# A change to a kernel

A Trainium2 kernel in raw Bass. Each change is traced through the code before it is run; then its result is given, and at the end why.

## The inputs

From the reference program:

~~~python
kernel_name = 'mk_recurrent_d1_jaxref_r8_95ae8a'
_drawn_inputs = setup_inputs
def setup_inputs(seed: int=0):
    np.random.seed(seed)
    _w = jnp.asarray
    def _L0_attn_setup():
        import jax, jax.numpy as jnp
        import numpy as np
        D_MODEL, N_HEADS, LATENT, ROPE = (512, 128, 64, 64)
        HEAD_DIM = D_MODEL // N_HEADS
        B, S = (2, 128)
        key = jax.random.key(seed)
        ks = jax.random.split(key, 9)
        def w(k, i, o):
            return jax.random.normal(k, (i, o), dtype=jnp.float32) * (1.0 / np.sqrt(i))
        return {'x': jax.random.normal(ks[0], (B, S, D_MODEL), dtype=jnp.float32), 'Wq_down': w(ks[1], D_MODEL, LATENT), 'Wq_up': w(ks[2], LATENT, N_HEADS * HEAD_DIM), 'Wq_rope': w(ks[3], D_MODEL, N_HEADS * ROPE), 'Wkv_down': w(ks[4], D_MODEL, LATENT), 'Wk_up': w(ks[5], LATENT, N_HEADS * HEAD_DIM), 'Wv_up': w(ks[6], LATENT, N_HEADS * HEAD_DIM), 'Wk_rope': w(ks[7], D_MODEL, ROPE), 'Wo': w(ks[8], N_HEADS * HEAD_DIM, D_MODEL)}
    _L0_attn_in = _L0_attn_setup()
    def _L0_ffn_setup():
        import jax, jax.numpy as jnp
        import numpy as np
        LORA_SCALING = 1.0 / 2.0
        def _qlora_linear(x, wq, A, B):
            w = jnp.tile(wq, (1, 4))
            base = x @ w.T
            lora = x @ A.T @ B.T
            return base + lora * LORA_SCALING
        key = jax.random.key(seed)
        ks = jax.random.split(key, 10)
        d, h, r = (512, 1376, 2)
        return {'x': jax.random.normal(ks[0], (16, 1, d), dtype=jnp.float32), 'w1q': jax.random.normal(ks[1], (h, d // 4), dtype=jnp.float32) * 0.02, 'a1': jax.random.normal(ks[2], (r, d), dtype=jnp.float32) * 0.02, 'b1': jax.random.normal(ks[3], (h, r), dtype=jnp.float32) * 0.02, 'w3q': jax.random.normal(ks[4], (h, d // 4), dtype=jnp.float32) * 0.02, 'a3': jax.random.normal(ks[5], (r, d), dtype=jnp.float32) * 0.02, 'b3': jax.random.normal(ks[6], (h, r), dtype=jnp.float32) * 0.02, 'w2q': jax.random.normal(ks[7], (d, h // 4), dtype=jnp.float32) * 0.02, 'a2': jax.random.normal(ks[8], (r, h), dtype=jnp.float32) * 0.02, 'b2': jax.random.normal(ks[9], (d, r), dtype=jnp.float32) * 0.02}
    _L0_ffn_in = _L0_ffn_setup()
    _d = {'L0_attn_x': _L0_attn_in['x'], 'L0_attn_Wq_down': _L0_attn_in['Wq_down'], 'L0_attn_Wq_up': _L0_attn_in['Wq_up'], 'L0_attn_Wq_rope': _L0_attn_in['Wq_rope'], 'L0_attn_Wkv_down': _L0_attn_in['Wkv_down'], 'L0_attn_Wk_up': _L0_attn_in['Wk_up'], 'L0_attn_Wv_up': _L0_attn_in['Wv_up'], 'L0_attn_Wk_rope': _L0_attn_in['Wk_rope'], 'L0_attn_Wo': _L0_attn_in['Wo'], 'L0_ffn_w1q': _L0_ffn_in['w1q'], 'L0_ffn_a1': _L0_ffn_in['a1'], 'L0_ffn_b1': _L0_ffn_in['b1'], 'L0_ffn_w3q': _L0_ffn_in['w3q'], 'L0_ffn_a3': _L0_ffn_in['a3'], 'L0_ffn_b3': _L0_ffn_in['b3'], 'L0_ffn_w2q': _L0_ffn_in['w2q'], 'L0_ffn_a2': _L0_ffn_in['a2'], 'L0_ffn_b2': _L0_ffn_in['b2']}
    _x0 = _d['L0_attn_x']
    _d['L0_attn_x'] = jax.random.normal(jax.random.fold_in(jax.random.key(seed), 1), (8, 256, 512), dtype=_x0.dtype)
    del _x0
    return _d
def setup_inputs(seed=0):
    import zlib
    import numpy as np
    out = dict(_drawn_inputs(seed))
    spreads = {}
    factors = {}
    for name, (base, spread) in spreads.items():
        noise = np.random.default_rng([zlib.crc32(name.encode()), seed]).standard_normal(out[name].shape)
        drawn = base * np.exp(spread * noise) if base else spread * noise
        out[name] = jnp.asarray(drawn.astype(out[name].dtype))
    for name, factor in factors.items():
        out[name] = (out[name] * factor).astype(out[name].dtype)
    return out
~~~

## The kernel

This version passes the check below. Parts that the changes do not touch are left out, as marked.

~~~python
import concourse.bass as bass
from concourse import mybir
from contextlib import ExitStack
F32 = mybir.dt.float32
F32R = mybir.dt.float32r
ALU = mybir.AluOpType
ACT = mybir.ActivationFunctionType
AX = mybir.AxisListType
B, S, D = 8, 256, 512
T = B * S
H, HD, LAT, ROPE = 128, 4, 64, 64
KD = D // 128
GH = 16
G = H // GH
SH = 4
NS = GH // SH
NT = G * B
# ... lines 18 to 22 left out
CH = 512
NC = T // CH
EPS = 1e-5
def hold(eng, passed, semaphore, value):
    eng.wait_ge(semaphore, value)
    eng.sem_inc(passed, 1)
# ... lines 29 to 31 left out
def over_chunks(eng, body):
    body(0)
    with eng.Fori(1, NC) as c:
        body(c)
def over_chunks_more(eng, body):
    body(0, True)
    with eng.Fori(1, NC - 1) as c:
        body(c, True)
    body(NC - 1, False)
def load_attention(sp, o_dram, num, den, c, nd_loaded):
    for kt in range(KD):
        for n, dst in enumerate((num, den)):
            sp.dma_start(dst[:, kt, :],
                         o_dram[2 * kt:2 * kt + 2, :, bass.ds(c * CH, CH)]
                         .rearrange("g (j r) n -> (g j) r n", j=SH)[:, 16 * n:16 * n + 16, :]).then_inc(nd_loaded, 16)
def attn_ffn_layer(nc, x, wq_down, wq_up, wq_rope, wkv_down, wk_up, wv_up, wk_rope, wo,
                   w1qT, a1T, b1T, w3qT, a3T, b3T, w2qT, a2T, b2T, out):
    v_dram = nc.dram_tensor("v_scratch", [T, H * HD], F32, kind="Internal").ap()
    o_dram = nc.dram_tensor("o_scratch", [G, 128, T], F32, kind="Internal").ap()
# ... lines 51 to 53 left out
    with top:
        def sb(ctx, name, shape, dt=F32):
            return ctx.enter_context(nc.sbuf_tensor(name, shape, dt))
        def sem(name):
            return top.enter_context(nc.semaphore(name))
        xh = sb(top, "xh", [128, KD, T], F32R)
        xl = sb(top, "xl", [128, KD, T], F32R)
        passed = sem("passed")
        attn = ExitStack()
        with attn:
            cT = sb(attn, "cT", [128, T])
            krh = sb(attn, "krh", [128, T], F32R)
            krlh = sb(attn, "krlh", [128, T], F32R)
            w_stage = sb(attn, "w_stage", [128, NS, KD, SH * ROPE])
            wh = sb(attn, "wh", [128, NS, KD, SH * ROPE], F32R)
            wl = sb(attn, "wl", [128, NS, KD, SH * ROPE], F32R)
# ... lines 70 to 83 stand in the diff
        x_in = sb(ctx, "x_in", [128, T // 128, D])
        xn = sb(ctx, "xn", [128, NTL, D])
        stats = sb(ctx, "stats", [128, NTL, 6])
        mv = sb(ctx, "mv", [128, NTL, 2])
# ... lines 88 to 94 left out
        cc = sb(ctx, "cc", [128, CH])
        vs = sb(ctx, "vs", [128, NTL, H * HD])
        tp = [ctx.enter_context(nc.psum_tensor(f"tp{i}", [128, 512], F32)) for i in range(2)]
        cp = ctx.enter_context(nc.psum_tensor("cp", [128, CH], F32))
        kp = ctx.enter_context(nc.psum_tensor("kp", [128, CH], F32))
# ... lines 100 to 117 left out
        krh_done = sem("krh_done")
        krl_done = sem("krl_done")
# ... lines 120 to 122 left out
        def chunks(eng, body, loaded=None):
            body(0, True)
            if loaded is not None:
                for n in range(1, NC):
                    eng.wait_ge(loaded[n], 16)
            with eng.Fori(1, NC) as c:
                body(c, False)
        block = ctx.enter_context(nc.Block())
        @block.sync
        def _(sp):
# ... lines 133 to 142 left out
            sp.dma_start(up_all[0:64, :, 0:64], wq_up.rearrange("p (g n) -> p g n", g=G)).then_inc(up_loaded, 16)
            sp.dma_start(up_all[64:128, :, 64:128], wk_up.rearrange("p (g n) -> p g n", g=G)).then_inc(up_loaded, 16)
            for s in range(NS):
                sp.dma_start(w_stage[:, s], wq_rope[0, s].rearrange("p (k n) -> p k n", k=KD)).then_inc(w_staged[s], 16)
            def chunk(c):
                hold(sp, passed, vs_ready, (c + 1) * NTL)
                sp.dma_start(v_dram[bass.ds(c * CH, CH), :].rearrange("(n p) d -> p n d", p=128),
                             vs[:, :, :]).then_inc(v_stored, 16)
            over_chunks(sp, chunk)
# ... lines 152 to 154 left out
        def _(pool):
            nc.gpsimd.memset(ident[:, :], 0.0).then_inc(zeroed, 1)
            nc.gpsimd.memset(up_all[:, :, :], 0.0).then_inc(zeroed, 1)
            pool.wait_ge(zeroed, 2)
# ... lines 159 to 169 stand in the diff
            nc.scalar.activation(wsh[:, :, :], ws[:, :, :], ACT.Copy).then_inc(ws_hi, 1)
            def body(c, first):
                act.wait_ge(var_ready, c + 1)
                nc.scalar.activation(std[:, :], var[:, :], ACT.Sqrt).then_inc(std_ready, 1)
                for i in range(NTL):
                    act.wait_ge(transposed, c * NTL + i + 1)
                    nc.scalar.activation(xh[:, :, bass.ds(c * CH + i * 128, 128)],
                                         tp[i % 2][:, :].rearrange("p (k n) -> p k n", k=KD),
                                         ACT.Copy).then_inc(xh_done, 1)
                act.wait_ge(c_done, c + 1)
                wait(act, v_done, c * NTL)
# ... lines 181 to 186 stand in the diff
                    act.wait_ge(v_done, c * NTL + i + 1)
                    if i == 0:
                        wait(act, v_stored, 16 * c)
                    nc.scalar.activation(vs[:, i, :], vp[i % 2][:, :], ACT.Copy).then_inc(vs_ready, 1)
            chunks(act, body)
        @block.vector
        def _(dve):
            def body(c, first):
                steps = [0]
                def link(ins):
                    steps[0] += 1
                    ins.then_inc(dve_step, 1)
                    hold(dve, passed, dve_step, c * 7 + steps[0])
                for i in range(NTL):
                    last = nc.vector.bn_stats(stats[:, i, :], x_in[:, bass.ds(c * NTL + i, 1), :].rearrange("p a d -> p (a d)"))
                link(last)
                for i in range(NTL):
                    last = nc.vector.bn_aggr(mv[:, i, :], stats[:, i, :])
                link(last)
# ... lines 206 to 213 left out
                for i in range(NTL):
                    nc.vector.tensor_scalar(xn[:, i, :], x_in[:, bass.ds(c * NTL + i, 1), :].rearrange("p a d -> p (a d)"),
                                            mv[:, i, 0:1], rs[:, 3, i:i + 1], ALU.subtract, ALU.mult).then_inc(xn_ready, 1)
                for i in range(NTL):
                    dve.wait_ge(xh_done, c * NTL + i + 1)
                    xs = bass.ds(c * CH + i * 128, 128)
                    nc.vector.tensor_tensor(xl[:, :, xs], tp[i % 2][:, :].rearrange("p (k n) -> p k n", k=KD),
                                            xh[:, :, xs], ALU.subtract).then_inc(xl_done, 1)
                if first:
                    dve.wait_ge(ws_hi, 1)
                    nc.vector.tensor_tensor(wsl[:, :, :], ws[:, :, :], wsh[:, :, :], ALU.subtract).then_inc(ws_ready, 1)
                dve.wait_ge(krh_done, c + 1)
                nc.vector.tensor_tensor(krlh[0:64, bass.ds(c * CH, CH)], kp[0:64, :],
                                        krh[0:64, bass.ds(c * CH, CH)], ALU.subtract).then_inc(krl_done, 1)
            dve.wait_ge(x_loaded[0], 16)
            chunks(dve, body, x_loaded)
        @block.tensor
        def _(pe):
            pe.wait_ge(ident_ready, 1)
            pe.wait_ge(small_loaded, 80)
            def chunk(c):
                for i in range(NTL):
# ... lines 236 to 240 left out
                    for k in range(KD):
                        last = nc.tensor.transpose(tp[i % 2][:, k * 128:(k + 1) * 128],
                                                   xn[:, i, k * 128:(k + 1) * 128], ident[:, :])
                    last.then_inc(transposed, 1)
                pe.wait_ge(xl_done, (c + 1) * NTL)
                pe.wait_ge(ws_ready, 1)
                xs = bass.ds(c * CH, CH)
                wait(pe, cc_ready, c)
                for dst, lo, done in ((cp, 0, c_done), (kp, 128, kr_done)):
                    if lo:
                        wait(pe, krl_done, 2 * c)
                    for k in range(KD):
                        for n, (w, xx) in enumerate(((wsh, xh), (wsh, xl), (wsl, xh))):
                            last = nc.tensor.matmul(dst[:, :], w[:, k, lo:lo + 128], xx[:, k, xs],
                                                    start=(k == 0 and n == 0), stop=(k == KD - 1 and n == 2))
                    last.then_inc(done, 1)
                pe.wait_ge(cc_ready, c + 1)
                for i in range(NTL):
                    if i < 2:
                        wait(pe, vs_ready, c * NTL)
                    else:
                        pe.wait_ge(vs_ready, c * NTL + i - 1)
# ... lines 263 to 270 stand in the diff
        slot1 = sb(ctx, "slot1", [128, NS, SH, S], F32R)
        slot2 = sb(ctx, "slot2", [128, NS, SH, S], F32R)
        k1 = sb(ctx, "k1", [128, NS, S], F32R)
        k2 = sb(ctx, "k2", [128, NS, S], F32R)
        content = sb(ctx, "content", [128, 3, S], F32R)
# ... lines 276 to 280 left out
        mrow = sb(ctx, "mrow", [SH * 2, NS, 128], F32R)
        o_sb = sb(ctx, "o_sb", [128, S])
        st = ctx.enter_context(nc.psum_tensor("st", [128, 2, SH, S], F32))
        sx = ctx.enter_context(nc.psum_tensor("sx", [128, 2, 512], F32))
# ... lines 285 to 292 stand in the diff
        ql_done = sem("ql_done")
        s2_done = sem("s2_done")
        k_ready = sem("k_ready")
        content_done = sem("content_done")
# ... lines 297 to 312 left out
        def iterations(eng, body):
            body(0, True, False, True)
            with eng.Fori(1, NT - 1) as t:
                body(t, False, False, True)
            body(NT - 1, False, False, False)
            body(NT, False, True, False)
        block = ctx.enter_context(nc.Block())
        @block.sync
        def _(sp):
            def load_content(tt, s):
                hold(sp, passed, ct_hi, tt + 1)
                hold(sp, passed, ct_lo, 2 * (tt + 1))
                hold(sp, passed, ct_copy, tt + 1)
                sp.dma_start(k1[64:KC, s, :].bitcast(F32),
                             content[64 + 16 * s:80 + 16 * s, :, :].bitcast(F32)).then_inc(ct_in[s], 16)
                for j in range(SH):
                    r = 64 + 12 * j
                    sp.dma_start(slot1[r:r + 12, s, j, :].bitcast(F32),
                                 content[16 * s + 4 * j:16 * s + 4 * j + 4, :, :].bitcast(F32)).then_inc(ct_in[s], 16)
            def load_v(tt, par):
                g, b = tt // B, tt % B
                sp.dma_start(v_it[:, bass.ds(par, 1), :, :].rearrange("p a k n -> p (a k) n"),
                             v_dram[bass.ds(b * S, S), bass.ds(g * (GH * HD), GH * HD)]
                             .rearrange("(k p) n -> p k n", p=128)).then_inc(v_loaded, 16)
            def store_o(tt):
                hold(sp, passed, o_evac, tt + 1)
                sp.dma_start(o_dram[bass.ds(tt // B, 1), :, bass.ds((tt % B) * S, S)]
                             .rearrange("a p n -> (a p) n"), o_sb[:, :]).then_inc(o_stored, 16)
            def max_row(tt, s, v):
                hold(sp, passed, mrow_ready, v + 1)
                sp.dma_start(slot1[112:113, s, :, :].bitcast(F32),
                             mrow[:, s, :].bitcast(F32)).then_inc(mrow_in[s], 16)
            def body(t, first, stage):
                for s in range(NS):
                    u = t * NS + s
                    if not first or s >= 2:
                        max_row(t, (s + 2) % NS, u - 2)
                    if not first or s >= 3:
                        hold(sp, passed, st_done, u * 2 - 4)
                    if s < NS - 1:
                        load_content(t, s + 1)
                    else:
                        load_content(t + 1, 0)
                        hold(sp, passed, vx_ready, t * NS + 1)
                        load_v(t + 1, (t + 1) % 2)
                        if not first:
                            store_o(t - 1)
                    if stage is not None:
# ... lines 361 to 367 stand in the diff
            with sp.Fori(1, B) as b:
                body(b, False, None)
            with sp.Fori(1, G - 1) as g:
                body(g * B, False, g)
                with sp.Fori(1, B) as b:
                    body(g * B + b, False, None)
            with sp.Fori((G - 1) * B, NT - 1) as t:
                body(t, False, None)
            t = NT - 1
            for s in range(NS):
                u = t * NS + s
                max_row(t, (s + 2) % NS, u - 2)
                if s < NS - 1:
                    hold(sp, passed, st_done, u * 2 - 4)
                    load_content(t, s + 1)
                else:
                    store_o(t - 1)
            for s in range(2):
                max_row(NT, (s + 2) % NS, NT * NS + s - 2)
            store_o(NT - 1)
# ... lines 388 to 402 stand in the diff
                nc.gpsimd.tensor_copy(up[:, :], up_all[:, bass.ds(g, 1), :].rearrange("p a n -> p (a n)")).then_inc(up_ready, 1)
            def body(t, b, first, refill_g):
                if refill_g is not None:
                    hold(pool, passed, content_done, t + 1)
                    copy_up(refill_g)
                bs = bass.ds(b * S, S)
                for s in range(NS):
                    u = t * NS + s
                    if not first:
                        hold(pool, passed, st_done, u * 2 - 6)
                    nc.gpsimd.tensor_copy(k1[0:64, s, :], krh[0:64, bs]).then_inc(k_ready, 1)
                    nc.gpsimd.tensor_copy(k2[:, s, :], krlh[:, bs]).then_inc(k_ready, 1)
                    if not first:
                        hold(pool, passed, av_done, u - 3)
                    if s == 0:
                        hold(pool, passed, v_loaded, 16 * (t + 1))
                    nc.gpsimd.tensor_copy(
                        vx[:, s, :, :, 4 * s:4 * s + 4],
                        v_it[:, bass.ds(t % 2, 1)].rearrange("p a k (j r) -> p (a k) j r", j=SH)
                        [:, :, :, 4 * s:4 * s + 4]).then_inc(vx_ready, 1)
# ... lines 423 to 436 stand in the diff
                body(b, b, False, None)
            body(B - 1, B - 1, False, 1)
            with pool.Fori(1, G - 1) as g:
                with pool.Fori(0, B - 1) as b:
                    body(g * B + b, b, False, None)
                body(g * B + (B - 1), B - 1, False, g + 1)
            with pool.Fori(0, B - 1) as b:
                body(b + (G - 1) * B, b, False, None)
            t = NT - 1
            for s in range(NS):
                u = t * NS + s
                hold(pool, passed, st_done, u * 2 - 6)
                nc.gpsimd.tensor_copy(k1[0:64, s, :], krh[0:64, (B - 1) * S:B * S]).then_inc(k_ready, 1)
                nc.gpsimd.tensor_copy(k2[:, s, :], krlh[:, (B - 1) * S:B * S]).then_inc(k_ready, 1)
                hold(pool, passed, av_done, u - 3)
                if s == 0:
                    hold(pool, passed, v_loaded, 16 * (t + 1))
                nc.gpsimd.tensor_copy(
                    vx[:, s, :, :, 4 * s:4 * s + 4],
                    v_it[:, t % 2].rearrange("p k (j r) -> p k j r", j=SH)[:, :, :, 4 * s:4 * s + 4]).then_inc(vx_ready, 1)
        @block.scalar
        def _(act):
            def content_hi(tt):
# ... lines 460 to 466 stand in the diff
                    if s == NS - 1 and not first:
                        act.wait_ge(av_done, t * NS)
                        act.wait_ge(o_stored, 16 * t)
                        nc.scalar.activation(o_sb[:, :], ob[:, 0, :], ACT.Copy).then_inc(o_evac, 1)
                    for kt in range(2):
                        if has_v:
                            v = u - 3
                            act.wait_ge(st_done, 2 * v + kt + 1)
                            if kt == 0 and not (first and s == 3):
                                act.wait_ge(av_done, v)
                            nc.scalar.activation(probs[:, kt], st[:, kt], ACT.Exp, scale=SCALE).then_inc(exp_done, 1)
                        if s == NS - 1 and kt == 0 and more:
                            for n in range(NS):
                                act.wait_ge(ct_in[n], 80 * (t + 1))
                            content_hi(t + 1)
                    if not last:
                        act.wait_ge(proj_done, u + 1)
                        if not first:
                            act.wait_ge(st_done, u * 2 - 6)
# ... lines 486 to 494 stand in the diff
        @block.vector
        def _(dve):
            def content_lo(tt):
                dve.wait_ge(ct_hi, tt + 1)
                for lo, piece in ((0, 1), (64, 2)):
                    nc.vector.tensor_tensor(content[lo:lo + 64, piece, :], ob[lo:lo + 64, 1, :],
                                            content[lo:lo + 64, 0, :], ALU.subtract).then_inc(ct_lo, 1)
            def body(t, first, last, more):
                for s in range(NS if not last else 2):
                    u = t * NS + s
                    if not first or s >= 2:
                        sv = (s + 2) % NS
                        dve.wait_ge(mt_done, u - 1)
                        nc.vector.tensor_copy(mrow[:, sv, :], sx[0:SH * 2, 0, 0:128]).then_inc(mrow_ready, 1)
                    if (not first or s >= 1) and not (last and s >= 1):
                        dve.wait_ge(qh_done, 2 * u)
                        sv = (s + 3) % NS
                        nc.vector.tensor_copy(slot2[0:64, sv, :, :], slot1[0:64, sv, :, :]).then_inc(s2_done, 1)
                    if (not first or s >= 1) and not (last and s >= 1):
                        v, sv = u - 1, (s + 3) % NS
                        for j in range(SH):
                            if j == 2 and s == NS - 1 and more:
                                content_lo(t + 1)
                            dve.wait_ge(smax_done, v * SH + j + 1)
                            nc.vector.tensor_reduce(mx[:, sv, 2 * j:2 * j + 2],
                                                    sx[:, j % 2, :].rearrange("p (a k) -> p a k", a=2),
                                                    axis=AX.X, op=ALU.max).then_inc(max_done, 1)
                    if not last:
                        for e in range(2):
# ... lines 524 to 529 stand in the diff
        def _(pe):
            def content_product(tt):
                pe.wait_ge(up_ready, tt // B + 1)
                nc.tensor.matmul(ob[:, 1, :], up[:, :], cT[:, bass.ds((tt % B) * S, S)],
                                 start=True, stop=True).then_inc(content_done, 1)
            def transpose_max(s, v):
                pe.wait_ge(max_done, v * SH + SH)
                nc.tensor.transpose(sx[0:SH * 2, 0, 0:128], mx[:, s, :], ident[:, :]).then_inc(mt_done, 1)
            def scores(s, v, first, between=None):
                pe.wait_ge(ql_done, 2 * v + 2)
                pe.wait_ge(s2_done, v + 1)
                for kt in range(2):
                    ks = slice(kt * 128, kt * 128 + 128)
                    if not first:
                        pe.wait_ge(exp_done, 2 * v - 1 + kt)
                    for n, (kk, q, rows) in enumerate(((k1, slot1, KC + 1), (k2, slot2, 128))):
                        for hf in range(2):
                            last = nc.tensor.matmul(st[:, kt, 2 * hf:2 * hf + 2, :], kk[0:rows, s, ks],
                                                    q[0:rows, s, 2 * hf:2 * hf + 2, :],
                                                    start=(n == 0), stop=(n == 1))
                    last.then_inc(st_done, 1)
                    if kt == 0 and between is not None:
                        transpose_max(*between)
            def row_scores(s, v, j, first):
                if j >= 2 or not first:
                    pe.wait_ge(max_done, v * SH + j - 1)
                for qt in range(2):
                    last = nc.tensor.matmul(sx[:, j % 2, qt * S:(qt + 1) * S],
                                            slot1[0:KC, s, j, qt * 128:qt * 128 + 128], k1[0:KC, s, :],
                                            start=True, stop=True)
                last.then_inc(smax_done, 1)
            def project(t, s, bs):
                for p in range(2):
                    for k in range(KD):
                        for n, (w, xx) in enumerate(((wh, xh), (wh, xl), (wl, xh))):
                            last = nc.tensor.matmul(pj[:, p, :], w[:, s, k, 128 * p:128 * p + 128], xx[:, k, bs],
                                                    start=(k == 0 and n == 0), stop=(k == KD - 1 and n == 2))
                last.then_inc(proj_done, 1)
            def values(s, v):
                for kt in range(2):
                    for j in range(SH):
                        last = nc.tensor.matmul(ob[32 * j:32 * j + 32, 0, :], vx[:, s, kt, j, :], probs[:, kt, j, :],
                                                start=(s == 0 and kt == 0), stop=(s == NS - 1 and kt == 1),
                                                tile_position=(0, 32 * j))
                last.then_inc(av_done, 1)
            def body(t, first, last, more):
                bs = bass.ds((t % B) * S, S)
                for s in range(NS if not last else 3):
                    u = t * NS + s
                    has_v3 = not first or s >= 3
                    has_v1 = (not first or s >= 1) and not (last and s >= 1)
                    s3, s1 = (s + 1) % NS, (s + 3) % NS
                    if has_v3:
# ... lines 583 to 585 left out
                        scores(s3, v, first, ((s + 2) % NS, u - 2) if not last or s < 2 else None)
                    elif first and s == 2:
                        transpose_max(0, 0)
                    if s == NS - 1:
                        if not first:
                            pe.wait_ge(o_evac, t)
                        if more:
                            content_product(t + 1)
                    if has_v1:
                        v = u - 1
                        tv = t if s >= 1 else t - 1
                        pe.wait_ge(qh_done, 2 * v + 2)
                        pe.wait_ge(ct_in[s1], 80 * (tv + 1))
                        pe.wait_ge(k_ready, 2 * v + 2)
                        if not (first and s == 1):
                            pe.wait_ge(mrow_ready, v)
                        row_scores(s1, v, 0, first and s == 1)
                        row_scores(s1, v, 1, first and s == 1)
                    if not last:
                        pe.wait_ge(w_ready, (t // B) * NS + s + 1)
                        if not (first and s == 0):
# ... lines 607 to 611 left out
                    if has_v3:
                        v = u - 3
                        pe.wait_ge(exp_done, 2 * v + 2)
                        pe.wait_ge(vx_ready, v + 1)
                        if s == NS - 1 and more:
                            pe.wait_ge(ct_lo, 2 * (t + 2))
                        values(s3, v)
            pe.wait_ge(init_done, 7)
            content_product(0)
            pe.wait_ge(ct_lo, 2)
            iterations(pe, body)
def finish(nc, sb, sem, passed, x_tok, xh, xl, o_dram, wo, w1qT, a1T, b1T, w3qT, a3T, b3T, w2qT, a2T, b2T, out_tok):
    ctx = ExitStack()
    with ctx:
        NR = len(FR)
# ... lines 627 to 638 left out
        num = sb(ctx, "num", [128, KD, CH])
        den = sb(ctx, "den", [128, KD, CH])
        nd_loaded = sem("nd_loaded")
        recip = sem("recip_done")
        setup_ffn(nc, sb, sem, passed, xh, xl, wo, w1qT, a1T, b1T, w3qT, a3T, b3T, w2qT, a2T, b2T,
                  w13h, w13l, w2h, w2l, woh, wol, b13, lr, sh, sl, a2, b2, o_dram, num, den, nd_loaded, recip)
        ffn_and_output(nc, sb, sem, passed, x_tok, xh, xl, o_dram, w13h, w13l, w2h, w2l, woh, wol, b13, lr, sh, sl,
                       a2, b2, num, den, nd_loaded, recip, out_tok)
def setup_ffn(nc, sb, sem, passed, xh, xl, wo, w1qT, a1T, b1T, w3qT, a3T, b3T, w2qT, a2T, b2T,
              w13h, w13l, w2h, w2l, woh, wol, b13, lr, sh, sl, a2, b2, o_dram, num, den, nd_loaded, recip):
# ... lines 649 to 651 left out
    with ctx:
# ... lines 653 to 663 left out
        sp_ = ctx.enter_context(nc.psum_tensor("sump", [128, CH], F32))
        lp = ctx.enter_context(nc.psum_tensor("lp", [96, CH], F32))
# ... lines 666 to 708 left out
        def _(pool):
# ... lines 710 to 723 left out
            nc.gpsimd.tensor_tensor(wol[:, :, :], rawo[:, :, :], woh[:, :, :], ALU.subtract).then_inc(lo, 1)
        @block.scalar
        def _(act):
            act.wait_ge(eye, 1)
            nc.scalar.activation(oner[:, :], one[:, :], ACT.Copy).then_inc(la_hi, 1)
            act.wait_ge(la_ready, 3)
            nc.scalar.activation(lah[:, :, :], la[:, :, :], ACT.Copy).then_inc(la_hi, 1)
            def b_hi_part(hf):
                act.wait_ge(loaded[4], 96 * (hf + 1))
                nc.scalar.activation(b13[:, :, hf * FH:(hf + 1) * FH], rawb[:, :, :], ACT.Copy).then_inc(b_hi, 1)
            act.wait_ge(loaded[1], 32)
            nc.scalar.activation(w13h[:, :, :], raw13[:, :, :], ACT.Copy).then_inc(hi, 1)
            def chunk(c):
                cs = bass.ds(c * CH, CH)
                act.wait_ge(sum_done, c + 1)
                nc.scalar.activation(sh[:, cs], sp_[:, :], ACT.Copy).then_inc(sh_done, 1)
                act.wait_ge(lp_done, c + 1)
                wait(act, lr_done, c)
                nc.scalar.activation(lr[0:64, cs], lp[0:64, :], ACT.Copy, scale=0.5)
                nc.scalar.activation(lrt[64:96, :], lp[64:96, :], ACT.Copy, scale=0.5).then_inc(lrh_done, 1)
# ... lines 744 to 747 left out
            nc.scalar.activation(woh[:, :, :], rawo[:, :, :], ACT.Copy).then_inc(hi, 1)
# ... lines 749 to 754 left out
        def _(dve):
            dve.wait_ge(la_hi, 2)
            nc.vector.tensor_tensor(lal[:, :, :], la[:, :, :], lah[:, :, :], ALU.subtract).then_inc(la_split, 1)
            dve.wait_ge(hi, 1)
            nc.vector.tensor_tensor(w13l[:, :, :], raw13[:, :, :], w13h[:, :, :], ALU.subtract).then_inc(lo, 1)
            def chunk(c):
                cs = bass.ds(c * CH, CH)
                dve.wait_ge(sh_done, c + 1)
                nc.vector.tensor_tensor(sl[:, cs], sp_[:, :], sh[:, cs], ALU.subtract).then_inc(sl_done, 1)
                dve.wait_ge(lrh_done, c + 1)
                nc.vector.scalar_tensor_tensor(out=lr[64:96, cs], in0=lp[64:96, :], scalar=0.5, in1=lrt[64:96, :],
                                               op0=ALU.mult, op1=ALU.subtract).then_inc(lr_done, 1)
            def b_lo_part(hf):
                dve.wait_ge(b_hi, hf + 1)
                fs = slice(hf * FH, (hf + 1) * FH)
                nc.vector.tensor_tensor(b13[32:64, :, fs], rawb[32:64, :, :], b13[32:64, :, fs],
                                        ALU.subtract).then_inc(b_lo, 1)
# ... lines 772 to 786 left out
        def _(pe):
            pe.wait_ge(la_hi, 1)
            def chunk(c, first=False):
                cs = bass.ds(c * CH, CH)
                wait(pe, sl_done, c)
                for k in range(KD):
                    for xx in (xh, xl):
                        last = nc.tensor.matmul(sp_[:, :], oner[:, :], xx[:, k, cs],
                                                start=(k == 0 and xx is xh), stop=(k == KD - 1 and xx is xl))
                last.then_inc(sum_done, 1)
                if first:
                    pe.wait_ge(la_hi, 2)
                    pe.wait_ge(la_split, 1)
                wait(pe, lr_done, c)
                for k in range(KD):
                    for n, (w, xx) in enumerate(((lah, xh), (lah, xl), (lal, xh))):
                        last = nc.tensor.matmul(lp[:, :], w[:, k, :], xx[:, k, cs],
                                                start=(k == 0 and n == 0), stop=(k == KD - 1 and n == 2))
                last.then_inc(lp_done, 1)
# ... lines 806 to 808 left out
def ffn_and_output(nc, sb, sem, passed, x_tok, xh, xl, o_dram, w13h, w13l, w2h, w2l, woh, wol, b13, lr, sh, sl,
# ... lines 810 to 814 left out
    with ctx:
# ... lines 816 to 826 left out
        zp = ctx.enter_context(nc.psum_tensor("zp", [128, CH], F32))
# ... lines 828 to 850 left out
        def _(sp):
            def chunk(c, more):
                def load_xt(i):
                    sp.dma_start(xt[:, i % 2, :], x_tok[:, bass.ds(c * NI + i, 1), :]
                                 .rearrange("p a d -> p (a d)")).then_inc(xt_loaded[i % 2], 16)
                wait(sp, res_done, c * NI)
                load_xt(0)
                load_xt(1)
                if more:
                    hold(sp, passed, ol_done, (c + 1) * KD)
                    load_attention(sp, o_dram, num, den, c + 1, nd_loaded)
                for i in range(NI):
                    hold(sp, passed, res_done, c * NI + i + 1)
                    sp.dma_start(out_tok[:, bass.ds(c * NI + i, 1), :].rearrange("p a d -> p (a d)"),
                                 res[:, i % 2, :]).then_inc(stored[i % 2], 16)
                    if i + 2 < NI:
                        load_xt(i + 2)
# ... lines 868 to 871 left out
        def _(pool):
# ... lines 873 to 875 left out
            def chunk(c, more):
                for i in range(NI):
                    if more:
                        normalise(c + 1, i)
                    hold(pool, passed, xt_loaded[i % 2], 16 * (c * (NI // 2) + i // 2 + 1))
                    hold(pool, passed, prod_done, c * NI + i + 1)
                    nc.gpsimd.tensor_tensor(res[:, i % 2, :], res[:, i % 2, :], xt[:, i % 2, :], ALU.add).then_inc(res_done, 1)
# ... lines 883 to 885 left out
        def hi_part(act, c, r):
# ... lines 887 to 890 left out
            nc.scalar.activation(hh[0:n, r, :], hsum[0:n, 1, :], ACT.Copy).then_inc(hh_done, 1)
        @block.scalar
        def _(act):
            def chunk(c):
                for m in range(MT):
                    r = m // 4
                    n = FR[r]
                    act.wait_ge(gate_done, c * MT + m + 1)
                    if m >= 2:
                        act.wait_ge(hid_done, c * MT + m - 1)
                    else:
                        wait(act, hid_done, c * MT)
                    nc.scalar.activation(gate[0:n, m % 2, :], gp[m % 2][0:n, :], ACT.Silu).then_inc(silu_done, 1)
                    if 2 <= m < 2 + KD:
                        act.wait_ge(on_done, c * KD + m - 1)
                        if m == 2:
                            wait(act, a_done, c * NI)
                        nc.scalar.activation(oh[:, m - 2, :], num[:, m - 2, :], ACT.Copy).then_inc(oh_done, 1)
                    if m % 4 == 1 and m > 4:
                        hi_part(act, c, r - 1)
                hi_part(act, c, NR - 1)
                act.wait_ge(zmm_done, (c + 1) * NR)
                nc.scalar.activation(z[:, :], zp[:, :], ACT.Copy, scale=0.5).then_inc(z_ready, 1)
                for i in range(NI):
                    act.wait_ge(y_done, c * NI + i + 1)
                    if i >= 2:
                        act.wait_ge(prod_done, c * NI + i - 1)
                    else:
                        wait(act, prod_done, c * NI)
                    nc.scalar.activation(gt[:, i % 2, :], yp[i % 2][:, :], ACT.Silu).then_inc(g_done, 1)
            over_chunks(act, chunk)
        @block.vector
        def _(dve):
            def chunk(c, more):
                for m in range(MT):
# ... lines 926 to 942 left out
                    if j == 3:
                        dve.wait_ge(hh_done, c * NR + r + 1)
                        nc.vector.tensor_tensor(hl[0:n, r, :], hsum[0:n, 1, :], hh[0:n, r, :],
                                                ALU.subtract).then_inc(hl_done, 1)
                    if 3 <= m < 3 + KD:
                        dve.wait_ge(oh_done, c * KD + m - 2)
                        nc.vector.tensor_tensor(ol[:, m - 3, :], num[:, m - 3, :], oh[:, m - 3, :],
                                                ALU.subtract).then_inc(ol_done, 1)
# ... lines 951 to 965 left out
        def _(pe):
            def chunk(c):
                cs = bass.ds(c * CH, CH)
                def low_rank(r):
# ... lines 970 to 973 left out
                    for j in range(4):
                        last = nc.tensor.matmul(zp[32 * j:32 * j + 32, :], a2[0:n, r, j, :], hid[0:n, r % 2, j, :],
                                                start=(r == 0), stop=(r == NR - 1), tile_position=(0, 32 * j))
                    last.then_inc(zmm_done, 1)
                def attn_out(i):
# ... lines 979 to 982 left out
                    for k in range(KD):
                        for n, (o, w) in enumerate(((oh, woh), (oh, wol), (ol, woh))):
                            last = nc.tensor.matmul(ap[i % 2][:, :], o[:, k, i * 128:(i + 1) * 128], w[:, k, :],
                                                    start=(k == 0 and n == 0), stop=(k == KD - 1 and n == 2))
                    last.then_inc(a_done, 1)
# ... lines 988 to 1055 left out
~~~

## The check

Each version is built for the chip and then run in the instruction-level simulator with its race detector on. The run must end, and the outputs must be finite and agree with the reference within bounds. A version can fail by a data race, a semaphore race, a deadlock, NaN or inf, wrong values, a read of memory that it has not written, or a refusal by the build. The simulator fills memory that was never written with NaN and refuses most reads of bytes that still belong to an earlier tile.

## Change 1, to the kernel above

~~~diff
--- before.py
+++ after.py
@@ -70,14 +70,16 @@
             up_all = sb(attn, "up_all", [128, G, 128])
             ident = sb(attn, "ident", [128, 128])
             w_staged = [sem(f"w_staged{s}") for s in range(NS)]
+            w_hi = sem("w_hi")
+            w_ready = sem("w_ready")
             project_inputs(nc, sb, sem, passed, x_tok, wq_down, wkv_down, wk_rope, wv_up, wq_up, wk_up, v_dram,
-                           xh, xl, cT, krh, krlh, up_all, ident, w_stage, wq_rope, w_staged)
-            attention(nc, sb, sem, passed, xh, xl, cT, krh, krlh, w_stage, wh, wl, wq_rope, w_staged, up_all,
-                      ident, v_dram, o_dram)
+                           xh, xl, cT, krh, krlh, up_all, ident, w_stage, wh, wl, wq_rope, w_staged, w_hi, w_ready)
+            attention(nc, sb, sem, passed, xh, xl, cT, krh, krlh, w_stage, wh, wl, wq_rope, w_staged, w_hi,
+                      w_ready, up_all, ident, v_dram, o_dram)
         finish(nc, sb, sem, passed, x_tok, xh, xl, o_dram, wo, w1qT, a1T, b1T, w3qT, a3T, b3T, w2qT, a2T, b2T,
                out_tok)
 def project_inputs(nc, sb, sem, passed, x_tok, wq_down, wkv_down, wk_rope, wv_up, wq_up, wk_up, v_dram,
-                   xh, xl, cT, krh, krlh, up_all, ident, w_stage, wq_rope, w_staged):
+                   xh, xl, cT, krh, krlh, up_all, ident, w_stage, wh, wl, wq_rope, w_staged, w_hi, w_ready):
     NTL = CH // 128
     ctx = ExitStack()
     with ctx:
@@ -159,11 +161,11 @@
             nc.gpsimd.affine_select(out=ident[:, :], in_=ident[:, :], compare_op=ALU.not_equal, fill=1.0,
                                     base=0, pattern=[[-1, 128]], channel_multiplier=1).then_inc(ident_ready, 1)
             pool.wait_ge(ident_ready, 1)
-            def chunk(c):
-                hold(pool, passed, krh_done, c + 1)
-                nc.gpsimd.tensor_copy(krlh[64:128, bass.ds(c * CH, CH)],
-                                      krh[64:128, bass.ds(c * CH, CH)]).then_inc(krl_done, 1)
-            over_chunks(pool, chunk)
+            for s in range(NS):
+                pool.wait_ge(w_staged[s], 16)
+                nc.gpsimd.tensor_copy(wh[:, s], w_stage[:, s]).then_inc(w_hi, 1)
+                pool.wait_ge(w_hi, s + 1)
+                nc.gpsimd.tensor_tensor(wl[:, s], w_stage[:, s], wh[:, s], ALU.subtract).then_inc(w_ready, 1)
         @block.scalar
         def _(act):
             act.wait_ge(small_loaded, 80)
@@ -181,6 +183,7 @@
                 nc.scalar.activation(cc[:, :], cp[:, :], ACT.Copy).then_inc(cc_ready, 1)
                 act.wait_ge(kr_done, c + 1)
                 nc.scalar.activation(krh[:, bass.ds(c * CH, CH)], kp[:, :], ACT.Copy).then_inc(krh_done, 1)
+                nc.scalar.activation(krlh[64:128, bass.ds(c * CH, CH)], kp[64:128, :], ACT.Copy).then_inc(krl_done, 1)
                 act.wait_ge(cc_ready, c + 1)
                 nc.scalar.activation(cT[:, bass.ds(c * CH, CH)], cc[:, :], ACT.Copy)
                 for i in range(NTL):
@@ -263,8 +266,8 @@
                     nc.tensor.matmul(vp[i % 2][:, :], cc[64:128, i * 128:(i + 1) * 128], wv[64:128, :],
                                      start=True, stop=True).then_inc(v_done, 1)
             over_chunks(pe, chunk)
-def attention(nc, sb, sem, passed, xh, xl, cT, krh, krlh, w_stage, wh, wl, wq_rope, w_staged, up_all, ident,
-              v_dram, o_dram):
+def attention(nc, sb, sem, passed, xh, xl, cT, krh, krlh, w_stage, wh, wl, wq_rope, w_staged, w_hi, w_ready,
+              up_all, ident, v_dram, o_dram):
     KC = 64 + 3 * HD * SH
     ctx = ExitStack()
     with ctx:
@@ -285,8 +288,6 @@
         pj = ctx.enter_context(nc.psum_tensor("pj", [128, 2, S], F32))
         ob = ctx.enter_context(nc.psum_tensor("ob", [128, 2, S], F32))
         init_done = sem("init_done")
-        w_hi = sem("w_hi")
-        w_ready = sem("w_ready")
         up_ready = sem("up_ready")
         proj_done = sem("proj_done")
         qh_done = sem("qh_done")
@@ -361,7 +362,7 @@
                         hold(sp, passed, w_ready, stage * NS + s + 1)
                         sp.dma_start(w_stage[:, s], wq_rope[bass.ds(stage + 1, 1), s].rearrange("a p (k n) -> (a p) k n", k=KD)).then_inc(w_staged[s], 16)
             sp.sem_inc(o_stored, 16)
-            sp.wait_ge(init_done, 3)
+            sp.wait_ge(init_done, 7)
             load_v(0, 0)
             load_content(0, 0)
             body(0, True, 0)
@@ -388,15 +389,12 @@
             sp.wait_ge(o_stored, 16 * (NT + 1))
         @block.gpsimd
         def _(pool):
-            nc.gpsimd.memset(slot1[:, :, :, :].bitcast(F32), 0.0).then_inc(init_done, 1)
             nc.gpsimd.memset(k1[:, :, :].bitcast(F32), -1.0).then_inc(init_done, 1)
             nc.gpsimd.memset(vx[:, :, :, :, :], 0.0).then_inc(init_done, 1)
-            pool.wait_ge(init_done, 3)
+            pool.wait_ge(init_done, 2)
             for s in range(NS):
                 nc.gpsimd.memset(vx[:, s, :, :, 16 + 4 * s:20 + 4 * s], 1.0).then_inc(init_done, 1)
             def refill(g, s):
-                hold(pool, passed, w_staged[s], 16 * (g + 1))
-                nc.gpsimd.tensor_copy(wh[:, s], w_stage[:, s]).then_inc(w_hi, 1)
                 hold(pool, passed, w_hi, g * NS + s + 1)
                 nc.gpsimd.tensor_tensor(wl[:, s], w_stage[:, s], wh[:, s], ALU.subtract).then_inc(w_ready, 1)
             def copy_up(g):
@@ -423,14 +421,11 @@
                     if s == NS - 1:
                         content_copies(t + 1)
                     if refill_g is not None:
-                        hold(pool, passed, qh_done, 2 * u + 2)
                         refill(refill_g, s)
             def content_copies(tt):
                 hold(pool, passed, ct_hi, tt + 1)
                 nc.gpsimd.tensor_copy(content[0:64, 2, :], content[0:64, 0, :]).then_inc(ct_copy, 1)
             copy_up(0)
-            for s in range(NS):
-                refill(0, s)
             content_copies(0)
             body(0, 0, True, None)
             with pool.Fori(1, B - 1) as b:
@@ -460,7 +455,7 @@
                 act.wait_ge(content_done, tt + 1)
                 nc.scalar.activation(content[64:128, 1, :], ob[64:128, 1, :], ACT.Copy)
                 nc.scalar.activation(content[:, 0, :], ob[:, 1, :], ACT.Copy).then_inc(ct_hi, 1)
-            def body(t, first, last, more):
+            def body(t, first, last, more, refill_g):
                 for s in range(NS if not last else 3):
                     u = t * NS + s
                     has_v = not first or s >= 3
@@ -486,9 +481,23 @@
                         for e in range(2):
                             nc.scalar.activation(slot1[0:64, s, e:SH:2, :], pj[64 * e:64 * e + 64, :, :],
                                                  ACT.Copy).then_inc(qh_done, 1)
-            act.wait_ge(init_done, 3)
+                    if refill_g is not None:
+                        act.wait_ge(w_staged[s], 16 * (refill_g + 1))
+                        nc.scalar.activation(wh[:, s], w_stage[:, s], ACT.Copy).then_inc(w_hi, 1)
             content_hi(0)
-            iterations(act, body)
+            act.wait_ge(init_done, 7)
+            body(0, True, False, True, None)
+            with act.Fori(1, B - 1) as b:
+                body(b, False, False, True, None)
+            body(B - 1, False, False, True, 1)
+            with act.Fori(1, G - 1) as g:
+                with act.Fori(0, B - 1) as b:
+                    body(g * B + b, False, False, True, None)
+                body(g * B + (B - 1), False, False, True, g + 1)
+            with act.Fori(0, B - 1) as b:
+                body(b + (G - 1) * B, False, False, True, None)
+            body(NT - 1, False, False, False, None)
+            body(NT, False, True, False, None)
             act.wait_ge(av_done, NT * NS)
             act.wait_ge(o_stored, 16 * NT)
             nc.scalar.activation(o_sb[:, :], ob[:, 0, :], ACT.Copy).then_inc(o_evac, 1)
@@ -524,6 +533,7 @@
                             dve.wait_ge(qh_done, 2 * u + e + 1)
                             nc.vector.tensor_tensor(slot2[64:128, s, e:SH:2, :], pj[64 * e:64 * e + 64, :, :],
                                                     slot1[0:64, s, e:SH:2, :], ALU.subtract).then_inc(ql_done, 1)
+            nc.vector.memset(slot1[:, :, :, :].bitcast(F32), 0.0).then_inc(init_done, 1)
             content_lo(0)
             iterations(dve, body)
         @block.tensor
~~~

### Trace

1. Hunks in order.
 - Top level: `w_hi` and `w_ready` are created before both phases and passed on; `wh`, `wl`, `w_stage` go to `project_inputs`.
 - `project_inputs`, GpSimd: the `krlh[64:128]` copy loop goes; a `range(NS)` loop writes `wh[:, s]` and `wl[:, s]`.
 - `project_inputs`, ScalarE: one activation `kp[64:128] -> krlh[64:128]`, incrementing `krl_done`.
 - `attention`: signature; the two local semaphores go.
 - Sync: `init_done` wait 3 becomes 7.
 - GpSimd: the `slot1` memset goes, the wait becomes 2; `refill` loses its `wh` copy; the `qh_done` hold and the initial `refill(0, s)` go.
 - ScalarE: new `refill_g` argument, `wh` copy, explicit loops, `init_done` wait 7 after `content_hi(0)`.
 - VectorE: `slot1` memset, incrementing `init_done`.

2. Weights of group 0. Sync issues `sp.dma_start(w_stage[:, s], ...).then_inc(w_staged[s], 16)` without a chunk wait before it. GpSimd waits `w_staged[s]` 16, copies `wh[:, s]` (`w_hi` = s+1), waits `w_hi` s+1, then writes `wl[:, s]` (`w_ready` = s+1). All operands are SBUF, legal for GpSimd, and `wh`/`wl` live in the `attn` stack, outliving the first phase. After the loop `w_hi` = `w_ready` = 4. The projection waits `w_ready` (t//B)*4+s+1, so t=0, s=0..3 waits 1..4. Closed.

3. Does `krl_done` keep its count? VectorE adds one and ScalarE adds one per chunk: 2, 4, 6, 8. TensorE has `wait(pe, krl_done, 2 * c)` before rewriting `kp`, which needs both increments of every earlier chunk, and chunk c's own come only after `kr_done` c+1. The wait is a complete total, so it is unambiguous.

4. Can the new ScalarE read of `kp[64:128]` collide with VectorE's `kp[0:64]` after `krh_done`? Both are in one bank, but partitions 0-63 are quadrants 0-1 and 64-127 are quadrants 2-3. The Trainium skill's PSUM page measures different quadrants of one bank as clean. The value is the same copy to F32R that `krh` received. Closed by the partition ranges.

5. Later groups. Sync at t = g*8 (stage g) holds `w_ready` g*4+s+1, then loads group g+1, bringing `w_staged[s]` to 16*(g+2). ScalarE at t = g*8+7 uses refill_g = g+1 and waits 16*(g+2). For g=0: `w_staged` 32, loaded at t=0. For g=6: t=55, wait 128, loaded at t=48. The counts match.

6. WAR on `wh` and `wl` now that the GpSimd `qh_done` hold is gone. ScalarE passes `act.wait_ge(proj_done, u + 1)` before writing `wh[:, s]`, so the projection reading it is over. GpSimd holds `w_hi` g*4+s+1, an increment after that same wait, so `wl[:, s]` is covered too. `w_hi` in this phase comes only from ScalarE, in order, and from GpSimd only in the earlier block. Closed.

7. ScalarE loop coverage: t=0; 1..6; 7; for g=1..6, 8g..8g+6 then 8g+7; 56..62; 63; 64. That is the old `iterations` sequence with the same flags. GpSimd `refill` runs at the same t with the same g, so each ScalarE `w_hi` increment has its wait. No cycle: ScalarE's wait is for a DMA of seven iterations earlier.

8. `init_done` producers. GpSimd: `k1` memset (1), `vx` zero memset (1), four `vx` ones memsets (4). VectorE: `slot1` memset (1). Total 7. Sync, ScalarE and TensorE wait 7, which needs all seven; sync's `slot1` DMAs and ScalarE's `slot1` writes come after the memset. `content_hi(0)` moved before the wait touches `content` and `ob`, not the initialised buffers. These close.

9. The remaining wait is GpSimd's `pool.wait_ge(init_done, 2)`. Which increments can take the semaphore to 2? In the old text the wait of 3 followed three increments, all from GpSimd, with no other producer. In the new text `nc.vector.memset(slot1...).then_inc(init_done, 1)` is placed before `content_lo(0)`, at the start of VectorE's stream, with no printed wait in front of it. So {`k1`, `vx`} meets 2, and so does {`k1`, `slot1`}.

10. Does the second set matter? The wait guards `nc.gpsimd.memset(vx[:, s, :, :, 16 + 4 * s:20 + 4 * s], 1.0)`, which overwrites bytes of `vx` that the zero memset writes. If `slot1` finishes after `k1` but before `vx`, the wait is satisfied while the zero memset is outstanding. Nothing else orders that VectorE increment against the GpSimd wait: VectorE does not wait for GpSimd before its memset, and the wait does not reach the full count.

11. Could program order on GpSimd rescue it? The Trainium skill's GPSIMD page says completion of an instruction gates whatever waits on its semaphore, not the next Pool instruction. Each core serves its own 16 partitions, so the bytes may well land in order on the chip. That would save the data of `vx`, not the semaphore: the wait at 2 is still reachable by an unordered increment from a second engine.

12. Timing check. `slot1` has 4*4*256 = 4096 elements per partition, and the skill gives a memset one cycle per element whatever the dtype, about 4.3 us at 0.96 GHz. `k1` has 4*256 = 1024 elements. `slot1` probably finishes late, so the actual run may meet the wait by GpSimd's own two increments and compute right values. The fault is then one of ordering, which the detector judges independently of the values.

13. Weighing. The weight hand-over, `krl_done`, the `kp` read and the loops all close. The one open fault is `pool.wait_ge(init_done, 2)`, shared between GpSimd's memsets and VectorE's unordered increment. It is at the start of the attention phase. A semaphore race is the forecast; a data race on `vx` from the same line is the second possibility.

Verdict before the run: it fails with a semaphore race (chance of passing: 10 in 100).

### Result

The version failed with a semaphore race.

~~~text
SemaphoreRace: Pool (I-1365) waits for semaphore $132 init_done >= 2, which can be met by Pool (I-1362) (incremented it to 1), Pool (I-1363) (incremented it to 2) and also by Pool (I-1362) (incremented it to 1), DVE (I-2541) (incremented it to 3): on hardware the wait may pass after either.
~~~

## Trying a fix

Step 9 found it: `init_done` >= 2 can be met by the Pool pair I-1362, I-1363, or by I-1362 with DVE's I-2541, the `slot1` memset. The wait must count all three increments that may precede it; 3 does so, since the ones memsets follow. Waits of 7 are already full.

~~~diff
--- before.py
+++ after.py
@@ -392,5 +392,5 @@
             nc.gpsimd.memset(k1[:, :, :].bitcast(F32), -1.0).then_inc(init_done, 1)
             nc.gpsimd.memset(vx[:, :, :, :, :], 0.0).then_inc(init_done, 1)
-            pool.wait_ge(init_done, 2)
+            pool.wait_ge(init_done, 3)
             for s in range(NS):
                 nc.gpsimd.memset(vx[:, s, :, :, 16 + 4 * s:20 + 4 * s], 1.0).then_inc(init_done, 1)
~~~

Before the wait only `k1`, `vx` and `slot1` can add to `init_done`, so 3 needs all of them, and the four ones memsets bring 7. VectorE reaches its memset without waiting for GpSimd, so no cycle arises, and no semaphore or buffer is added. The remaining risk is a fault hidden behind the first, in the weight hand-over or the VectorE and ScalarE accesses; the printed counts there close. Chance of passing: 88 in 100.

The patched version passed the check.

The run confirms that a wait of 3 meets the check; it tested neither a chip, where the patched version was not run, nor any hunk alone. The patch cures the fault, with more order than needed: the four ones memsets of `vx` now also wait for the `slot1` memset, an overlap given up. "The wait must count all three increments" is too strong, since a separate semaphore for `slot1` would also serve.

## Why change 1 failed

For a wait for at least a count, an increment that it did not count is safe when it is ordered after the wait, or after the increments that the wait counted. This is how the tools judge a wait. The VectorE increment is ordered after neither. Before the change, all three counted memsets were GpSimd's, and the wait of 3 was the complete count before the ones memsets.

On a chip the early wait could release the 1.0 memset of `vx` while the zero memset is unfinished. Both take the same `vx` partitions from the same start, so each Q7 core writes only its own share, and the hazard that the Trainium skill's GPSIMD page describes is between different cores. Harm is therefore unclear (not run).

The trace in hindsight. The forecast of a semaphore race was right and reached the real cause: step 9 decided it, and its two sets are those of the message. Step 12's guess that `slot1` "probably finishes late" fits the message, where DVE brought the count to 3. The result settles that the detector judges the wait whatever the actual order. The patched version passes with the `krl_done`, `kp`, weight hand-over and loop lines of steps 2 to 7 unchanged, which supports their closing under the check. The data race on `vx` that step 13 put second was not reported; the patched wait needs the zero memset's increment and so removes its route.

To carry over. When an instruction moves to another engine but keeps its shared semaphore, recheck every wait below that semaphore's full total: an increment from the new engine that is ordered neither after the wait nor after the increments it counts can stand in for the one the wait was meant for.
